# A change to a kernel

A Trainium2 kernel in raw Bass. Each change is traced through the code before it is run; then its result is given, and at the end why.

## The inputs

From the reference program:

~~~python
kernel_name = 'mk_flamingo_gated_d2_seqx_r4_6a0ac6'
~~~

The reference program's inputs, by name, type and shape:

~~~text
x: float32 [8, 512, 256]
ctx_1024: float32 [8, 512, 256]
mask_Bx1xS2_if1: int32 [8, 1, 512]
g_xattn: float32 [2]
g_ffn: float32 [2]
L0_xattn_wq: float32 [256, 256]
L0_xattn_bq: float32 [256]
L0_xattn_wk: float32 [256, 256]
L0_xattn_bk: float32 [256]
L0_xattn_wv: float32 [256, 256]
L0_xattn_bv: float32 [256]
L0_xattn_wo: float32 [256, 256]
L0_xattn_bo: float32 [256]
L0_ffn_wg: float32 [256, 8]
L0_ffn_fc1_w: float32 [8, 1024, 256]
L0_ffn_fc1_b: float32 [8, 1024]
L0_ffn_fc2_w: float32 [8, 1024, 256]
L0_ffn_fc2_b: float32 [8, 256]
L0_ffn_ln_gamma: float32 [256]
L0_ffn_ln_beta: float32 [256]
L1_xattn_q_map: float32 [256, 256]
L1_xattn_k_map: float32 [256, 256]
L1_xattn_v_map: float32 [256, 256]
L1_xattn_output_map: float32 [256, 256]
L1_ffn_weight: float32 [256, 256]
L1_ffn_bias: float32 [256]
~~~

## The kernel

This version passes the check below. Parts that the changes do not touch are left out, as marked.

~~~python
from contextlib import ExitStack
import concourse.bass as bass
from concourse import mybir
F32 = mybir.dt.float32
BF16 = mybir.dt.bfloat16
F32R = mybir.dt.float32r
I32 = mybir.dt.int32
ACT = mybir.ActivationFunctionType
ALU = mybir.AluOpType
AX = mybir.AxisListType
ds = bass.ds
P = 128
B, SEQ, D = 8, 512, 256
TPB = SEQ // P
NT = B * TPB
N = B * SEQ
KD = D // P
H, DH = 16, 16
G, HG = 4, 4
# ... lines 20 to 26 left out
VW = DH + 1
# ... lines 28 to 37 left out
class Values:
    def __init__(self, S, l):
        self.ctx = ExitStack()
        self.rows = self.ctx.enter_context(S.nc.sbuf_tensor(f"values{l}", [P, NT, H, VW], F32))
    def of(self, b):
        return self.rows[:, b * TPB:(b + 1) * TPB, :, 0:DH]
    def count_column(self, e):
        return e.memset(self.rows[:, :, :, DH:VW], 1.0)
def past(value):
    return not isinstance(value, int) or value > 0
def rounds(e, lag, lead=0):
    def run(body):
        for i in range(B + lag):
# ... lines 51 to 70 left out
def build(nc, a, out, stop=99):
    ctx = ExitStack()
    with ctx:
        S = Shared()
        S.nc, S.a, S.out, S.w = nc, a, out, {}
        S.sem = lambda name: ctx.enter_context(nc.semaphore(name))
        S.stage_sems, S.sems_ctx = [], ExitStack()
        def sb(name, shape, dt=F32):
            return ctx.enter_context(nc.sbuf_tensor(name, shape, dt))
# ... lines 80 to 82 left out
        S.X = sb("X", [P, NT, D])
        S.BIG = sb("BIG", [P, NT, D])
        S.ident = sb("ident", [P, P])
        S.identb = sb("identb", [P, P], BF16)
        S.onesb = sb("onesb", [P, P], BF16)
        S.triu = sb("triu", [P, P], BF16)
        S.rank8 = sb("rank8", [P, E])
        S.half = sb("half", [P, TPB])
        S.tg = sb("tg", [P, 4])
        S.w0 = sb("w0", [P, 4, KD, D])
# ... lines 93 to 101 left out
        S.b1T = sb("b1T", [P, E * KF])
        S.idx = sb("idx", [P, 2, NT])
        S.gate = sb("gate", [P, 2, NT])
        S.logit = sb("logit", [P, NT, E])
        S.slot_get = sb("slot_get", [P, SLOTS], I32)
        S.slot_put = sb("slot_put", [P, SLOTS], I32)
        S.amax = sb("amax", [P, B])
        S.wscale, S.wrscale = sb("wscale", [P, 1]), sb("wrscale", [P, 1])
        S.wquant = sb("wquant", [P, KD, D], BF16)
        S.qs = [dram(f"qs{l}", (H, 2, DH, N)) for l in range(2)]
        S.ks = [dram(f"ks{l}", (H, 2, DH, N)) for l in range(2)]
        S.key_centre = [dram(f"key_centre{l}", (8, N)) for l in range(2)]
        S.query_centre = dram("query_centre", (8, SEQ))
        S.outs = [dram(f"outs{l}", (B * G, HG, 32, SEQ)) for l in range(2)]
        S.normed = dram("normed", (N, D))
        S.ytok = dram("ytok", (E * CAP + 2 * N, D))
# ... lines 118 to 135 left out
    S.stage_sems = []
def setup(S):
    nc, a = S.nc, S.a
    ctx, sb, ps, sem = scope(S, "s")
    with ctx:
# ... lines 141 to 148 left out
        pw = [ps(f"pw{j}", [P, KD, KD, P]) for j in range(4)]
        pb = ps("pb", [P, E * KF])
        pv = ps("pv", [P, D])
        S.ld_c, S.ld_x = [sem(f"ld_c{j}") for j in range(2)], [sem(f"ld_x{j}") for j in range(3)]
        S.ld_m, S.ld_small = [sem(f"ld_m{j}") for j in range(2)], sem("ld_small")
# ... lines 154 to 156 left out
        with nc.Block() as block:
# ... lines 158 to 175 left out
            def _(e):
                e.memset(S.ident[:, :], 0.0).then_inc(id0, 1)
                e.memset(S.onesb[:, :], 1.0).then_inc(id0, 1)
                e.memset(S.half[:, :], -0.5).then_inc(idd, 1)
# ... lines 180 to 201 left out
            def _(e):
                e.wait_ge(ld_g, 32)
                e.activation(S.tg[:, :], gl[:, :], ACT.Tanh).then_inc(ev, 1)
                for j, w in enumerate(("wq0", "wk0", "wv0", "wo0")):
                    if past(4 * j + 4):
                        e.wait_ge(tr, 4 * j + 4)
                    e.activation(S.w[w][:, :, :], pw[j][:, :, :, :], ACT.Copy, scale=0.25 if w == "wq0" else 1.0).then_inc(ev, 1)
                e.wait_ge(tr, 17)
                e.activation(S.b1T[:, :], pb[:, :], ACT.Copy).then_inc(ev, 1)
            @block.vector
            def _(e):
# ... lines 213 to 222 left out
                e.tensor_tensor(mparts[:, 1, :], mf[:, 1, :], mparts[:, 0, :], ALU.subtract).then_inc(c.up(), 1)
# ... lines 224 to 242 left out
def load_tokens(S, e, b0, b1, count):
    e.dma_start(S.X[:, b0 * TPB:b1 * TPB, :], S.a["x"][b0:b1, :, :].rearrange("b (t p) c -> p (b t) c", p=P)).then_inc(count, 16)
class Norm:
    def __init__(self, S, sb, sem, n="", sets=2):
        self.S, self.sets = S, sets
# ... lines 248 to 262 left out
    def power(self, e, b, j):
# ... lines 264 to 268 left out
        e.tensor_tensor(self.rstd[j][:, :], self.var[j][:, :], self.S.half[:, :], ALU.pow).then_inc(self.powed, 1)
    def apply(self, e, b, j, src, dst):
# ... lines 271 to 274 left out
        for t in range(TPB):
            e.tensor_scalar(dst[:, t, :], src[:, t, :], self.mv[j][:, t, 0:1], self.rstd[j][:, t:t + 1],
                            ALU.subtract, ALU.mult).then_inc(self.normed, 1)
# ... lines 278 to 298 left out
class Inputs:
    def __init__(self, S, l):
        self.S, self.l, self.ctx = S, l, ExitStack()
# ... lines 302 to 314 left out
    def clear(self, e):
# ... lines 316 to 325 left out
    def load_half(self, e, b):
        if 2 <= b < 2 + 2 * EARLY_GROUPS:
            n, half = (b - 2) // 2, (b - 2) % 2
            e.wait_ge(self.blank[n], 2)
            load_group(self.S, self.l, e, n, self.q[n], self.k[n], self.ld[n], range(half * (LOADS // 2), (half + 1) * (LOADS // 2)))
def load_group(S, l, e, n, q, k, count, which):
    b, g = n // G, n % G
    at = slice(b * SEQ, (b + 1) * SEQ)
    lo, hi = CENTRE
    moves = [(k[lo:hi, :, :], S.key_centre[l][:, at].rearrange("s (o t) -> s o t", o=1).broadcast_to([hi - lo, 2, SEQ])),
             (q[lo:hi, :, :], S.query_centre[:, :].rearrange("s (o t) -> s o t", o=1).broadcast_to([hi - lo, 2, SEQ]))]
    for hh in range(2):
        r, heads = FIRST_ROW[hh], slice(g * HG + hh, (g + 1) * HG, 2)
        moves += [(k[r:r + 2 * DH, :, :], S.ks[l][heads, 0:2, :, at].rearrange("h s d t -> (s d) h t")),
                  (q[r + DH:r + 3 * DH, :, :], S.qs[l][heads, 0:2, :, at].rearrange("h s d t -> (s d) h t")),
                  (k[r + 2 * DH:r + 3 * DH, :, :], S.ks[l][heads, 0, :, at].rearrange("h d t -> d h t")),
                  (q[r:r + DH, :, :], S.qs[l][heads, 0, :, at].rearrange("h d t -> d h t"))]
# ... lines 343 to 349 left out
class Projection:
    def __init__(self, sem, name, dst, full, parts, stored):
        self.name, self.dst, self.full, self.parts, self.stored = name, dst, full, parts, stored
        self.depth = len(parts)
        self.done, self.taken, self.high, self.low = (sem(f"{x}_{name}") for x in ("done", "taken", "high", "low"))
    def cut_high(self, e, b, evictions):
        e.wait_ge(self.taken, (b + 1) * evictions)
        if b >= self.depth:
            e.wait_ge(self.stored[b % self.depth], 64 * (b // self.depth))
        e.activation(self.parts[b % self.depth][HI], self.full[:, :, :], ACT.Copy).then_inc(self.high, 1)
    def cut_low(self, e, b):
        hi, lo = self.parts[b % self.depth]
        e.wait_ge(self.high, b + 1)
        e.tensor_tensor(lo, self.full[:, :, :], hi, ALU.subtract).then_inc(self.low, 1)
# ... lines 364 to 390 left out
def project(S):
    nc, a = S.nc, S.a
    S.values = values = Values(S, 0)
    S.inputs = inputs = Inputs(S, 0)
    ctx, sb, ps, sem = scope(S, "p")
    with ctx:
# ... lines 397 to 405 left out
        pC, pH = ps("pC", [P, KD, SEQ]), ps("pH", [P, KD, SEQ])
        pJ = [ps(f"pJ{j}", [P, KD, SEQ]) for j in range(2)]
        one, counted = sem("one"), sem("counted")
# ... lines 409 to 422 left out
        with nc.Block() as block:
# ... lines 424 to 454 left out
            def _(e):
# ... lines 456 to 471 left out
                for b in range(B):
# ... lines 473 to 476 left out
                    if b:
                        e.wait_ge(q0.taken, b * KD)
# ... lines 479 to 482 left out
                    e.wait_ge(k0.taken, (b + 1) * KD)
# ... lines 484 to 487 left out
            def _(e):
                nb.power(e, 0, 0)
                values.count_column(e).then_inc(counted, 1)
                inputs.clear(e)
# ... lines 492 to 501 left out
            def _(e):
                e.activation(bq4[:, :], S.w["bq"][:, :], ACT.Copy, scale=0.25).then_inc(one, 1)
                e.wait_ge(one, 1)
                for n, j in enumerate(raw):
                    e.activation(w[j][HI], raw[j][:, :, :], ACT.Copy).then_inc(whi, 1)
                def high_context(b):
# ... lines 508 to 510 left out
                    e.activation(cT[HI][:, :, :], pC[:, :, :], ACT.Copy).then_inc(high_c, 1)
                def high_tokens(b):
# ... lines 513 to 515 left out
                    e.activation(hT[HI][:, :, :], pH[:, :, :], ACT.Copy).then_inc(high_h, 1)
                high_context(0)
                for b in range(B):
# ... lines 519 to 523 left out
                    e.activation(values.of(b), by_head(as_tokens(v0_bank(b))), ACT.Copy).then_inc(v_taken, 1)
# ... lines 525 to 527 left out
                    for t in range(KD):
                        e.activation(q0.full[:, t, :], q0_bank(b)[:, t, :], ACT.Identity, bias=bq4[:, t:t + 1]).then_inc(q0.taken, 1)
                    q0.cut_high(e, b, KD)
            @block.vector
            def _(e):
                def mask(b):
                    e.wait_ge(S.ld_m[b % 2], 16 * (b // 2 + 1))
                    if b:
                        e.wait_ge(k0.taken, b * KD)
                    e.tensor_scalar(mb[:, :], mask_buffer(S, b), 0.0, None, ALU.not_equal).then_inc(mke, 1)
                def stats(b):
                    e.wait_ge(S.ld_x[min(b, 2)], 16)
                    nb.stats(e, b, 0, S.X[:, ds(b * TPB, TPB), :])
                def apply(b):
                    if b:
                        e.wait_ge(turned_h, b)
                    nb.apply(e, b, 0, S.X[:, ds(b * TPB, TPB), :], hn)
                def low_context(b):
                    e.wait_ge(high_c, b + 1)
                    e.tensor_tensor(cT[LO][:, :, :], pC[:, :, :], cT[HI][:, :, :], ALU.subtract).then_inc(low_c, 1)
                def low_tokens(b):
                    e.wait_ge(high_h, b + 1)
                    e.tensor_tensor(hT[LO][:, :, :], pH[:, :, :], hT[HI][:, :, :], ALU.subtract).then_inc(low_h, 1)
                stats(0)
                for n, j in enumerate(raw):
                    e.wait_ge(whi, n + 1)
                    e.tensor_tensor(w[j][LO], raw[j][:, :, :], w[j][HI], ALU.subtract).then_inc(wlo, 1)
                low_context(0)
                apply(0)
                mask(0)
                for b in range(B):
                    low_tokens(b)
                    e.wait_ge(mke, b + 1)
                    e.wait_ge(k0.done, b + 1)
                    if b:
                        e.wait_ge(k0.low, b)
                    for t in range(KD):
                        e.scalar_tensor_tensor(out=k0.full[:, t, :], in0=k0_bank(b)[:, t, :], scalar=S.w["bk"][:, t:t + 1],
                                               in1=mb[:, :], op0=ALU.add, op1=ALU.mult).then_inc(k0.taken, 1)
                    if b + 1 < B:
                        stats(b + 1)
                        mask(b + 1)
                        low_context(b + 1)
                        apply(b + 1)
                q0.cut_low(e, B - 1)
def out_rows(S, b, g):
    r, kd = (g % 2) * HALF, g // 2
    return S.BIG[r:r + HALF, b * TPB + kd * KD:b * TPB + (kd + 1) * KD, :].rearrange("p t d -> p (t d)")
def attended(S, b, k, t):
    return S.BIG[:, b * TPB + k * KD:b * TPB + (k + 1) * KD, :].rearrange("p t d -> p (t d)")[:, t * P:(t + 1) * P]
EARLY_BATCHES = 6
EARLY, LATE = range(2)
class Division:
    ROWS = slice(0, EARLY_BATCHES * H), slice(EARLY_BATCHES * H, B * H)
    def __init__(self, S, l):
        self.S, self.ctx = S, ExitStack()
        sb = lambda name, shape, dt=F32: self.ctx.enter_context(S.nc.sbuf_tensor(f"d{l}_{name}", shape, dt))
        self.den, self.rec = sb("den", [P, SEQ]), sb("rec", [P, SEQ])
        self.parts = [sb(f"parts{j}", [P, SEQ], F32R) for j in range(2)]
        self.pick = sb("pick", [P, P, DH], F32R)
        self.back = [S.sem(f"d{l}_back{j}") for j in range(2)]
        self.inverted, self.high, self.low, self.picked, self.spread, self.scaled = (
            S.sem(f"d{l}_{x}") for x in ("inverted", "high", "low", "picked", "spread", "scaled"))
    def make_pick(self, e):
        e.tensor_copy(self.pick[:, :, :], self.S.ident[:, :].rearrange("p (h o) -> p h o", o=1).broadcast_to([P, P, DH])
                      ).then_inc(self.picked, 1)
    def invert(self, e, part):
        batches = (EARLY_BATCHES, B - EARLY_BATCHES)[part]
        e.wait_ge(self.back[part], 2 * 16 * G * batches)
        e.reciprocal(self.rec[self.ROWS[part], :], self.den[self.ROWS[part], :]).then_inc(self.inverted, 1)
    def cut_high(self, e, part):
        e.wait_ge(self.inverted, part + 1)
        e.activation(self.parts[HI][self.ROWS[part], :], self.rec[self.ROWS[part], :], ACT.Copy).then_inc(self.high, 1)
    def cut_low(self, e, part):
        rows = self.ROWS[part]
        e.wait_ge(self.high, part + 1)
        e.tensor_tensor(self.parts[LO][rows, :], self.rec[rows, :], self.parts[HI][rows, :], ALU.subtract).then_inc(self.low, 1)
    def scale(self, e, src, b, k):
        rows = self.S.BIG[:, b * TPB + k * KD:b * TPB + (k + 1) * KD, :].rearrange("p t d -> p (t d)")
        e.wait_ge(self.spread, b * KD + k + 1)
        e.tensor_tensor(rows, rows, src[:, :], ALU.mult).then_inc(self.scaled, 1)
    def spread_rows(self, e, out, b, k):
        if b == 0 and k == 0:
            e.wait_ge(self.picked, 1)
            e.wait_ge(self.low, 1)
        if b == EARLY_BATCHES and k == 0:
            e.wait_ge(self.low, 2)
        rows = self.ROWS[EARLY] if b < EARLY_BATCHES else slice(0, P)
        heads = P // DH
        row = b * H + k * heads
        pick = self.pick[rows, row:row + heads, :].rearrange("p h o -> p (h o)")
        e.matmul(out[:, :], pick, self.parts[HI][rows, :], start=True, stop=False)
        e.matmul(out[:, :], pick, self.parts[LO][rows, :], start=False, stop=True).then_inc(self.spread, 1)
def attention(S, l):
    nc = S.nc
    S.division = division = Division(S, l)
    ctx, sb, ps, sem = scope(S, f"a{l}")
    U = 2 * TPB
# ... lines 626 to 633 stand in the diff
        k = inputs.k + [sb(f"k{j}", [P, 2, SEQ], F32R) for j in range(EARLY_GROUPS, G)]
        v = S.values.rows
        pexp = [inputs.room[:, 2 * t:2 * t + 2, :].rearrange("p a (k t) -> p (a k) t", k=KD) for t in range(TPB)]
        nmax = [sb(f"nmax{j}", [P, COLS]) for j in range(2)]
# ... lines 638 to 645 stand in the diff
            ldw, wred, wvc = sem("ldw"), sem("wred"), sem("wvc")
            wmax, wmaxg, wmaxc, wrec = (sb(x, [P, 1]) for x in ("wmax", "wmaxg", "wmaxc", "wrec"))
        clear = sem("clear")
        blank = [sem(f"blank{j}") for j in range(EARLY_GROUPS, G)]
        ld_first = inputs.ld + [sem(f"ld_first{j}") for j in range(EARLY_GROUPS, G)]
        ld = [sem(f"ld{j}", keep=True) for j in range(G)]
        mrow = [sem(f"mrow{j}") for j in range(G)]
# ... lines 653 to 662 stand in the diff
            else:
                e.wait_ge(ld[n % G], 16 * LOADS * (n // G))
        with nc.Block() as block:
            @block.sync
            def _(e):
                def subtract_maxima(n):
                    j = n % G
                    e.wait_ge(nturned, n + 1)
                    if n >= G:
                        e.wait_ge(scored, (n - G + 1) * U)
                    rows = q[j][MAX_ROWS[0]:MAX_ROWS[1], :, :].bitcast(F32).rearrange("s p (t i c) -> s (p t) i c", i=P // BLOCK, c=BLOCK)
                    for i in range(P // BLOCK):
                        e.dma_start(rows[:, :, i, :], nT[n % 2][i * BLOCK:(i + 1) * BLOCK, :]).then_inc(mrow[j], 16)
                def store_outputs(n):
                    e.wait_ge(taken, n + 1)
                    e.dma_start(S.outs[l][n, :, :, :], osb[n % 2][:, :]).then_inc(oput[n % 2], 16)
                def load_outputs(n):
                    back = division.back[EARLY if n // G < EARLY_BATCHES else LATE]
                    e.wait_ge(oput[n % 2], 16 * (n // 2 + 1))
                    e.dma_start(out_rows(S, n // G, n % G), S.outs[l][n, :, 0:DH, :]).then_inc(back, 16)
                    e.dma_start(division.den[n * HG:(n + 1) * HG, :], S.outs[l][n, :, DH, :]).then_inc(back, 16)
                def load_first(n):
                    e.wait_ge(blank[n - EARLY_GROUPS], 2)
                    load_group(S, l, e, n, q[n], k[n], ld_first[n], range(LOADS))
                load_first(EARLY_GROUPS)
                if l == 1:
                    e.dma_start(S.w["wq0"][:, :, :], S.a["L1_ffn_weight"].rearrange("(t p) c -> p t c", p=P)).then_inc(ldw, 16)
                subtract_maxima(0)
                for n in range(EARLY_GROUPS + 1, G):
                    load_first(n)
                for n in range(NG):
                    if n + 1 < NG:
                        subtract_maxima(n + 1)
                    if n:
                        store_outputs(n - 1)
                    if n >= 2:
                        load_outputs(n - 2)
                store_outputs(NG - 1)
                load_outputs(NG - 2)
                load_outputs(NG - 1)
            @block.gpsimd
            def _(e):
                def load(n):
                    e.wait_ge(scored, (n - G + 1) * U)
                    load_group(S, l, e, n, q[n % G], k[n % G], ld[n % G], range(LOADS))
                for j in range(EARLY_GROUPS, G):
                    for x in (q, k):
                        e.memset(x[j][:, :, :].bitcast(F32), 0.0).then_inc(blank[j - EARLY_GROUPS], 1)
                division.make_pick(e)
# ... lines 712 to 719 stand in the diff
                        x = S.X[:, tiles(n // G), :]
                        e.tensor_tensor(x, x, over_tiles(S.w["bo_b"]), ALU.add).then_inc(added, 1)
                if l == 1:
                    e.wait_ge(wvc, 1)
                    e.partition_all_reduce(wmaxg[:, :], wmax[:, :], P, bass.bass_isa.ReduceOp.max).then_inc(wred, 1)
            @block.tensor
            def _(e):
                def max_unit(m):
                    n, i = m // U, m % U
# ... lines 729 to 795 stand in the diff
                        t, p = i // 2, i % 2
# ... lines 797 to 804 stand in the diff
            @block.vector
            def _(e):
                def reduce(m):
# ... lines 808 to 823 stand in the diff
                    e.transpose(nT[n % 2][:, :], nparts[n % 2][:, :].bitcast(F32)).then_inc(nturned, 1)
                def quantise_weight():
                    w, wv, wm, wa = (S.w[x] for x in ("wq0", "wv0", "wo0", "wk1"))
                    c = Chain(wvc)
                    e.wait_ge(ldw, 16)
                    e.tensor_reduce(wmax[:, :], w[:, :, :], AX.XY, ALU.max, apply_absolute_value=True).then_inc(c.up(), 1)
                    e.wait_ge(wred, 1)
                    e.tensor_scalar(wmaxc[:, :], wmaxg[:, :], 1e-12, None, ALU.max).then_inc(c.up(), 1)
                    e.wait_ge(c.sem, c.k)
                    e.reciprocal(wrec[:, :], wmaxc[:, :]).then_inc(c.up(), 1)
                    e.wait_ge(c.sem, c.k)
                    e.tensor_scalar(S.wscale[:, :], wrec[:, :], FP8_MAX, None, ALU.mult).then_inc(c.up(), 1)
                    e.wait_ge(c.sem, c.k)
                    e.reciprocal(S.wrscale[:, :], S.wscale[:, :]).then_inc(c.up(), 1)
                    e.tensor_scalar(wv[:, :, :], w[:, :, :], S.wscale[:, 0:1], None, ALU.mult).then_inc(c.up(), 1)
                    e.wait_ge(c.sem, c.k)
                    mask_exponent(e, wa[:, :, :], wv[:, :, :]).then_inc(c.up(), 1)
                    e.wait_ge(c.sem, c.k)
                    make_m(e, wm[:, :, :], wa[:, :, :]).then_inc(c.up(), 1)
                    e.wait_ge(c.sem, c.k)
# ... lines 844 to 855 stand in the diff
                division.cut_low(e, EARLY)
def tiles(b):
    return ds(b * TPB, TPB)
def turn(e, S, out, src):
    for k in range(KD):
        for t in range(TPB):
            last = e.transpose(out[:, k, t * P:(t + 1) * P], src[:, t, k * P:(k + 1) * P], S.ident[:, :])
    return last
def apply_weight(e, out, srcT, w):
    for t in range(TPB):
        for k in range(KD):
            last = e.matmul(out[:, t, :], srcT[:, k, t * P:(t + 1) * P], w[:, k, :], start=(k == 0), stop=(k == KD - 1))
    return last
def over_tiles(v, n=TPB):
    return v[:, :].rearrange("p (o d) -> p o d", o=1).broadcast_to([P, n, D])
def output_product(e, S, out, b, w):
    for t in range(TPB):
        for k in range(KD):
            last = e.matmul(out[:, t, :], attended(S, b, k, t), w[:, k, :], start=(k == 0), stop=(k == KD - 1))
    return last
def route(S):
    nc, division = S.nc, S.division
    ctx, sb, ps, sem = scope(S, "r")
    with ctx:
        hT = sb("hT", [P, KD, SEQ])
        nb = Norm(S, sb, sem)
        nb.use_shift(sb, sem)
        pH = ps("pH", [P, KD, SEQ])
        pY = [ps(f"pY{j}", [P, TPB, D]) for j in range(2)]
        pL = ps("pL", [P, TPB, E])
        pD = ps("pD", [P, SEQ])
        zeros, zeroed, cleared = sb("zeros", [P, ZROWS, D]), sem("zeroed"), sem("cleared")
        kept = sem("kept")
        yd, upd, trh, hte, ld, lkept = (sem(x) for x in ("yd", "upd", "trh", "hte", "ld", "lkept"))
        with nc.Block() as block:
            @block.tensor
            def _(e):
                def spread(b, k):
                    if b or k:
                        e.wait_ge(division.scaled, b * KD + k)
                    division.spread_rows(e, pD, b, k)
                def output(b):
                    e.wait_ge(division.scaled, (b + 1) * KD)
                    if b >= 2:
                        e.wait_ge(upd, b - 1)
                    output_product(e, S, pY[b % 2], b, S.w["wo0"]).then_inc(yd, 1)
                def turn_normed(b):
                    nb.wait(e, b)
                    if b:
                        e.wait_ge(hte, b)
                    turn(e, S, pH, S.BIG[:, tiles(b), :]).then_inc(trh, 1)
                def logits(b):
                    e.wait_ge(hte, b + 1)
                    if b:
                        e.wait_ge(lkept, b)
                    apply_weight(e, pL, hT, S.w["wg"]).then_inc(ld, 1)
                for b in range(2):
                    for k in range(KD):
                        spread(b, k)
                output(0)
                spread(2, 0)
                output(1)
                spread(2, 1)
                for b in range(B):
                    if b + 3 < B:
                        spread(b + 3, 0)
                    turn_normed(b)
                    if b + 2 < B:
                        output(b + 2)
                    if b + 3 < B:
                        spread(b + 3, 1)
                    logits(b)
            @block.scalar
            def _(e):
                def take_turned(b):
                    e.wait_ge(trh, b + 1)
                    if b:
                        e.wait_ge(ld, b)
                    e.activation(hT[:, :, :], pH[:, :, :], ACT.Copy).then_inc(hte, 1)
                division.cut_high(e, LATE)
                for b in range(-1, B):
                    if b >= 0:
                        take_turned(b)
                    if b + 1 < B:
                        nb.activate(e, b + 1, S.X[:, tiles(b + 1), :], S.BIG[:, tiles(b + 1), :])
# ... lines 941 to 958 left out
            def _(e):
# ... lines 960 to 963 left out
                for i in range(B + 2):
                    if i < B:
                        x = S.X[:, tiles(i), :]
# ... lines 967 to 985 left out
    S.values.ctx.close()
def place(S):
    nc = S.nc
    ctx, sb, ps, sem = scope(S, "l")
    QUARTERS, QT = 4, NT // 2
    sem = lambda name, keep=True: S.sem(f"l_{name}")
    S.fc = ExpertWeights(S)
    with ctx:
        S.onehot = sb("onehot", [P, 2 * E, NT], BF16)
# ... lines 995 to 998 left out
        sel, keep, at, t2, t3, c0, c1, place_of, key = (sb(x, [P, 2, NT]) for x in (
            "sel", "keep", "at", "t2", "t3", "c0", "c1", "place_of", "key"))
# ... lines 1001 to 1008 left out
        pC, pT = ps("pC", [P, 2 * E, NT]), ps("pT", [P, 2 * E, NT])
        pS = ps("pS", [P, 2, SLOTS])
        mm, ramps, vc, exd, chosen, scaled, marked, built, slotted = (sem(x) for x in (
            "mm", "ramps", "vc", "exd", "chosen", "scaled", "marked", "built", "slotted"))
        with nc.Block() as block:
            @block.tensor
            def _(e):
                e.wait_ge(chosen, 1)
                flat = S.onehot[:, :, :].rearrange("p e t -> p (e t)")
                e.matmul(pC[:, :, :].rearrange("p e t -> p (e t)"), S.triu[:, :], flat, start=True, stop=True).then_inc(mm, 1)
                e.matmul(pT[:, :, :].rearrange("p e t -> p (e t)"), S.onesb[:, :], flat, start=True, stop=True).then_inc(mm, 1)
# ... lines 1020 to 1035 left out
            def _(e):
                e.wait_ge(vc, 2)
                e.activation(ex[:, :, :], less[:, :, :], ACT.Exp).then_inc(exd, 1)
# ... lines 1039 to 1043 left out
            def _(e):
                c = Chain(vc)
                each_expert = lambda v: v.rearrange("p (t o) -> p t o", o=1).broadcast_to([P, NT, E])
                e.tensor_reduce(lmax[:, :], S.logit[:, :, :], AX.X, ALU.max).then_inc(c.up(), 1)
                e.wait_ge(c.sem, c.k)
                e.tensor_tensor(less[:, :, :], S.logit[:, :, :], each_expert(lmax[:, :]), ALU.subtract).then_inc(c.up(), 1)
                e.wait_ge(exd, 1)
                e.tensor_reduce(lsum[:, :], ex[:, :, :], AX.X, ALU.add).then_inc(c.up(), 1)
# ... lines 1052 to 1056 left out
                for kk in range(2):
                    e.tensor_reduce(top[:, kk, :], score[:, :, :], AX.X, ALU.max).then_inc(c.up(), 1)
# ... lines 1059 to 1064 left out
                    e.tensor_reduce(topr[:, kk, :], rank[:, :, :], AX.X, ALU.max).then_inc(c.up(), 1)
# ... lines 1066 to 1086 left out
                e.wait_ge(mm, 2)
# ... lines 1088 to 1096 left out
                e.tensor_tensor(loc[:, :, :], src[:, :, :], tot[:, :, :], ALU.subtract).then_inc(c.up(), 1)
# ... lines 1098 to 1105 left out
                for kk in range(2):
                    e.tensor_reduce(sel[:, kk, :], loc[:, kk * E:(kk + 1) * E, :].rearrange("p x t -> p t x"), AX.X, ALU.add).then_inc(c.up(), 1)
                e.wait_ge(c.sem, c.k)
                e.tensor_scalar(at[:, :, :], sel[:, :, :], -1.0, None, ALU.add).then_inc(c.up(), 1)
                e.wait_ge(c.sem, c.k)
                e.tensor_scalar(t2[:, :, :], at[:, :, :], 1.0 / P, -(P - 1) / (2.0 * P), ALU.mult, ALU.add).then_inc(c.up(), 1)
                e.tensor_scalar(keep[:, :, :], at[:, :, :], float(CAP), None, ALU.is_lt).then_inc(c.up(), 1)
# ... lines 1113 to 1117 left out
                e.scalar_tensor_tensor(out=c0[:, :, :], in0=c1[:, :, :], scalar=-float(P), in1=at[:, :, :],
# ... lines 1119 to 1175 left out
    S.sems_ctx = ExitStack()
class ExpertWeights:
    GROUPS = 4
    def __init__(self, S):
        self.S, self.ctx = S, ExitStack()
# ... lines 1181 to 1208 left out
    def take_fc1(self, e, n, x, w):
# ... lines 1210 to 1212 left out
        cut(e, self.w1T[x][HI][:, k, j0 * P:(j0 + 4) * P], self.w1T[x][LO][:, k, j0 * P:(j0 + 4) * P],
            self.pw[w % 2][:, :, :], self.wte, 2 * m)
    def take_fc1_high(self, e, n, x, w):
# ... lines 1216 to 1219 left out
        e.activation(self.w1T[x][HI][:, k, j0 * P:(j0 + 4) * P], self.pw[w % 2][:, :, :], ACT.Copy).then_inc(self.wte, 1)
    def take_fc1_low(self, e, n, x, w):
        m, k, j0 = n * self.GROUPS + w, w // 2, (w % 2) * 4
        e.wait_ge(self.wte, 2 * m + 1)
        e.tensor_tensor(self.w1T[x][LO][:, k, j0 * P:(j0 + 4) * P], self.pw[w % 2][:, :, :],
                        self.w1T[x][HI][:, k, j0 * P:(j0 + 4) * P], ALU.subtract).then_inc(self.wte, 1)
    def cut_fc2_high(self, e, n, x, w):
        m, at = n * self.GROUPS + w, slice(2 * w, 2 * w + 2)
# ... lines 1228 to 1231 left out
        e.activation(self.w2[x][HI][:, at, :], self.raw2[:, at, :], ACT.Copy).then_inc(self.w2e, 1)
    def cut_fc2_low(self, e, n, x, w):
        m, at = n * self.GROUPS + w, slice(2 * w, 2 * w + 2)
        e.wait_ge(self.w2e, 2 * m + 1)
        e.tensor_tensor(self.w2[x][LO][:, at, :], self.raw2[:, at, :], self.w2[x][HI][:, at, :], ALU.subtract).then_inc(self.w2e, 1)
    def cut_fc2(self, e, n, x, w):
# ... lines 1238 to 1240 left out
        at = slice(2 * w, 2 * w + 2)
        cut(e, self.w2[x][HI][:, at, :], self.w2[x][LO][:, at, :], self.raw2[:, at, :], self.w2e,
            2 * (n * self.GROUPS + w))
def cut(e, hi, lo, src, count, before):
# ... lines 1245 to 1247 left out
    e.tensor_tensor(lo, src, hi, ALU.subtract).then_inc(count, 1)
def experts(S):
    nc, a = S.nc, S.a
    ctx, sb, ps, sem = scope(S, "e")
    with ctx:
# ... lines 1253 to 1259 left out
        pX = ps("pX", [P, KD, CHUNK])
        pH = [ps(f"pH{j}", [P, 2, CHUNK]) for j in range(KF // 2)]
        pY = ps("pY", [P, 2, D])
# ... lines 1263 to 1266 left out
        S.yst = yst = [sem(f"yst{j}", keep=True) for j in range(2)]
# ... lines 1268 to 1277 left out
        with nc.Block() as block:
# ... lines 1279 to 1296 left out
            def _(e):
# ... lines 1298 to 1306 left out
                def body(e, i, last):
                    for x in range(2):
                        n = i * 2 + x
                        for ch in range(NCH):
# ... lines 1311 to 1317 left out
                            for q in range(HQ):
                                if past((m - 1) * HQ + q + 1):
                                    e.wait_ge(act, (m - 1) * HQ + q + 1)
                                for f in (2 * q, 2 * q + 1):
                                    for k in range(KD):
                                        for n_pass, (pl, pr) in enumerate(PASSES):
                                            mm = e.matmul(pH[q][:, f % 2, :], w1T[x][pl][:, k, f * P:(f + 1) * P],
                                                          rowsT[j][pr][:, k, :], start=(k == 0 and n_pass == 0),
                                                          stop=(k == KD - 1 and n_pass == 2))
                                mm.then_inc(up, 1)
# ... lines 1328 to 1336 left out
                            for t in range(2):
                                for f in range(KF):
# ... lines 1339 to 1341 left out
                                    for n_pass, (pl, pr) in enumerate(PASSES):
                                        mm = e.matmul(pY[:, t, :], hid[pl][:, f, t * P:(t + 1) * P], w2[x][pr][:, f, :],
                                                      start=(f == 0 and n_pass == 0), stop=(f == KF - 1 and n_pass == 2))
                            mm.then_inc(down, 1)
# ... lines 1346 to 1348 left out
            def _(e):
                def body(e, i, last):
                    for x in range(2):
                        n = i * 2 + x
                        for ch in range(NCH):
                            m = n * NCH + ch
                            for q in range(HQ):
# ... lines 1356 to 1369 left out
                                e.activation(hid[HI][:, 2 * q:2 * q + 2, :], full[q % 2][:, :, :], ACT.Copy).then_inc(hi, 1)
                pairs(body)(e)
            @block.vector
            def _(e):
                def take_rows(m, j):
                    if past(m + 1):
                        e.wait_ge(trr, m + 1)
                    cut(e, rowsT[j][HI][:, :, :], rowsT[j][LO][:, :, :], pX[:, :, :], rte, 2 * m)
                def body(e, i, last):
                    for x in range(2):
                        n = i * 2 + x
                        for ch in range(NCH):
# ... lines 1382 to 1384 left out
                            for q in range(HQ):
# ... lines 1386 to 1388 left out
                                e.tensor_tensor(hid[LO][:, 2 * q:2 * q + 2, :], full[q % 2][:, :, :],
                                                hid[HI][:, 2 * q:2 * q + 2, :], ALU.subtract).then_inc(lo, 1)
# ... lines 1391 to 1407 left out
            def _(e):
# ... lines 1409 to 1415 left out
                for m in range(E * NCH):
# ... lines 1417 to 1419 left out
                    if m < B:
                        x = S.X[:, tiles(m), :]
# ... lines 1422 to 1433 left out
def combine(S):
    nc = S.nc
    S.values = values = Values(S, 1)
    S.inputs = inputs = Inputs(S, 1)
    ctx, sb, ps, sem = scope(S, "c")
    with ctx:
# ... lines 1440 to 1448 left out
        pH, pQ = ps("pH", [P, KD, SEQ]), ps("pQ", [P, KD, SEQ])
        pC, pK = ps("pC", [P, KD, SEQ]), ps("pK", [P, KD, SEQ])
# ... lines 1451 to 1458 left out
        with nc.Block() as block:
            @block.gpsimd
            def _(e):
# ... lines 1462 to 1479 left out
                values.count_column(e).then_inc(counted, 1)
                inputs.clear(e)
# ... lines 1482 to 1493 left out
            def _(e):
                def low_queries(b):
                    hi, lo = q1[b % 2]
                    e.wait_ge(q_high, b + 1)
                    e.scalar_tensor_tensor(out=lo, in0=pQ[:, :, :], scalar=0.25, in1=hi,
                                           op0=ALU.mult, op1=ALU.subtract).then_inc(q_low, 1)
                for b in range(B):
                    x, acc = S.X[:, tiles(b), :], S.BIG[:, tiles(b), :]
# ... lines 1502 to 1510 left out
                    for t in range(TPB):
                        e.scalar_tensor_tensor(out=acc[:, t, :], in0=acc[:, t, :], scalar=nb1.mv[0][:, t, 0:1],
                                               in1=S.w["gamma_b"][:, :], op0=ALU.subtract, op1=ALU.mult).then_inc(centred, 1)
# ... lines 1514 to 1527 left out
            def _(e):
# ... lines 1529 to 1538 left out
                def values_of(b):
                    e.wait_ge(k1.taken, b + 1)
# ... lines 1541 to 1565 left out
            def _(e):
                def take_context(b):
# ... lines 1568 to 1570 left out
                    e.activation(cT[b % 2][:, :, :], pC[:, :, :], ACT.Copy).then_inc(taken_c, 1)
                def take_keys(b):
# ... lines 1573 to 1575 left out
                    e.activation(k1.full[:, :, :], pK[:, :, :], ACT.Copy).then_inc(k1.taken, 1)
                    k1.cut_high(e, b, 1)
                def take_values(b):
                    e.wait_ge(v_done, b + 1)
                    e.activation(values.of(b), by_head(as_tokens(pK)), ACT.Copy).then_inc(v_taken, 1)
                def normalise(b):
# ... lines 1582 to 1584 left out
                    for t in range(TPB):
                        e.activation(hn[:, t, :], S.X[:, b * TPB + t, :], ACT.Identity, bias=shift[b % 2][:, t:t + 1],
                                     scale=nb2.rstd[b % 2][:, t:t + 1]).then_inc(nb2.normed, 1)
                def take_turned(b):
# ... lines 1589 to 1591 left out
                    e.activation(hT[:, :, :], pH[:, :, :], ACT.Copy).then_inc(hte, 1)
                def high_queries(b):
# ... lines 1594 to 1596 left out
                    e.activation(q1[b % 2][HI], pQ[:, :, :], ACT.Copy, scale=0.25).then_inc(q_high, 1)
# ... lines 1598 to 1637 left out
def merge(S):
    nc, division = S.nc, S.division
    ctx, sb, ps, sem = scope(S, "m")
    with ctx:
        nb = Norm(S, sb, sem)
        nb.use_shift(sb, sem)
        pY = [ps(f"pY{j}", [P, TPB, D]) for j in range(2)]
        pD = [ps(f"pD{j}", [P, SEQ]) for j in range(KD)]
        pW = ps("pW", [P, KD, D], BF16)
        yd, upd, maxed, wtr, wte = (sem(x) for x in ("yd", "upd", "maxed", "wtr", "wte"))
        with nc.Block() as block:
# ... lines 1649 to 1670 left out
            def _(e):
                e.wait_ge(wtr, 1)
                e.activation(quantised_weight(S), pW[:, :, :], ACT.Copy).then_inc(wte, 1)
                division.cut_high(e, LATE)
                for b in range(B):
                    nb.activate(e, b, S.X[:, tiles(b), :], S.BIG[:, tiles(b), :])
# ... lines 1677 to 1681 left out
            def _(e):
# ... lines 1683 to 1685 left out
                def update(b):
                    x = S.X[:, tiles(b), :]
# ... lines 1688 to 1694 left out
                def greatest(b):
                    nb.wait(e, b)
                    e.tensor_reduce(S.amax[:, b:b + 1], S.BIG[:, tiles(b), :], AX.XY, ALU.max,
                                    apply_absolute_value=True).then_inc(maxed, 1)
# ... lines 1699 to 1712 left out
    S.values.ctx.close()
MAGIC = 1.5 * 2.0 ** 20
LEAST = 2.0 ** -6 * MAGIC
def quantise(S):
    nc = S.nc
    ctx, sb, ps, sem = scope(S, "q")
    with ctx:
# ... lines 1720 to 1731 left out
        pV = ps("pV", [P, KD, SEQ], BF16)
        pA, pB = ps("pA", [1, P]), ps("pB", [P, 1])
        pY = [ps(f"pY{j}", [P, TPB, D]) for j in range(2)]
# ... lines 1735 to 1739 left out
        with nc.Block() as block:
# ... lines 1741 to 1754 left out
            def _(e):
                def scale_rows(b):
                    if b >= 3:
                        e.wait_ge(added, b - 2)
                    e.activation(v[b % 3][:, :, :], S.BIG[:, tiles(b), :], ACT.Copy, scale=scale[:, 0:1]).then_inc(scaled, 1)
# ... lines 1760 to 1762 left out
                def take_turned(b):
# ... lines 1764 to 1766 left out
                    e.activation(vqT[b % 2][:, :, :], pV[:, :, :], ACT.Copy).then_inc(vte, 1)
# ... lines 1768 to 1809 left out
            def _(e):
# ... lines 1811 to 1815 left out
                def round_off(b):
# ... lines 1817 to 1825 left out
                    e.scalar_tensor_tensor(out=vq[j][:, :, :], in0=big[j][:, :, :], scalar=LEAST, in1=m[j][:, :, :],
                                           op0=ALU.subtract, op1=ALU.subtract).then_inc(rounded, 1)
                def output(b):
# ... lines 1829 to 1831 left out
                    e.scalar_tensor_tensor(out=o[b % 2][:, :, :], in0=pY[b % 2][:, :, :], scalar=inv[:, 0:1], in1=S.X[:, tiles(b), :],
                                           op0=ALU.mult, op1=ALU.add).then_inc(fin, 1)
                c = Chain(factored)
                e.tensor_reduce(am[:, :], S.amax[:, :], AX.X, ALU.max).then_inc(c.up(), 1)
                e.wait_ge(turned, 1)
                e.tensor_reduce(top[:, :], pA[:, :], AX.X, ALU.max).then_inc(c.up(), 1)
# ... lines 1838 to 1857 left out
                e.tensor_tensor(rest1[:, :], lift[:, :], lift1[:, :], ALU.subtract).then_inc(c.up(), 1)
# ... lines 1859 to 1862 left out
                e.tensor_tensor(rest2[:, :], rest1[:, :], lift2[:, :], ALU.subtract).then_inc(c.up(), 1)
# ... lines 1864 to 1893 left out
~~~

## The check

Each version is built for the chip and then run in the instruction-level simulator with its race detector on. The run must end, and the outputs must be finite and agree with the reference within bounds. A version can fail by a data race, a semaphore race, a deadlock, NaN or inf, wrong values, a read of memory that it has not written, or a refusal by the build. The simulator fills memory that was never written with NaN and refuses most reads of bytes that still belong to an earlier tile. The race detector takes semaphore waits and drains, with what follows from them, as order. Queue order serves between TensorE's matmuls and transposes, except in the row-tile case below; on another engine it does not order a compute instruction's write after an earlier compute instruction's read, whatever the distance. It also counts as data races, when nothing orders them, two engines on one PSUM bank and 32-partition quadrant, reads included; two matmuls from different row tiles of one tiling mode into one bank and quadrant; and two Pool instructions in which different Q7 cores both read or both write the same 16 partitions, the cores being counted from each operand's start partition. A wait on an engine's compute instruction covers its earlier compute instructions. Most reads of SBUF or PSUM bytes last written under another tensor's name are refused, padding included.

## Change 1, to the kernel above

~~~diff
--- before.py
+++ after.py
@@ -626,8 +626,8 @@
     NG = B * G
     COLS = HG * TPB
     BLOCK = 32
-    AHEAD = 2 * U - 2
-    PAIRED = NG * U - AHEAD
+    AHEAD = 2 * U
+    LAG = ((4, 0), (5, 1), (5, 2), (6, 3), (7, 4), (8, 5), (9, 6), (10, 7))
     with ctx:
         inputs = S.inputs
         q = inputs.q + [sb(f"q{j}", [P, 2, SEQ], F32R) for j in range(EARLY_GROUPS, G)]
@@ -638,8 +638,9 @@
         nparts = [sb(f"nparts{j}", [P, 2 * COLS], F32R) for j in range(2)]
         nT = [sb(f"nT{j}", [P, BLOCK]) for j in range(2)]
         osb = [sb(f"osb{j}", [P, SEQ]) for j in range(2)]
-        ring = [ps(f"ring{j}", [P, 2, SEQ]) for j in range(3)]
-        pout = [ps(f"pout{j}", [P, SEQ]) for j in range(2)]
+        scores = [ps(f"scores{j}", [P, 2, SEQ]) for j in range(2)]
+        tops = [ps(f"tops{j}", [P, SEQ]) for j in range(3)]
+        pout = ps("pout", [P, SEQ])
         if l == 0:
             biased, added = sem("biased"), sem("added")
         else:
@@ -653,10 +654,6 @@
         maxed, reduced, cut, nturned = (sem(x) for x in ("maxed", "reduced", "cut", "nturned"))
         scored, exped, summed, taken = (sem(x) for x in ("scored", "exped", "summed", "taken"))
         oput = [sem(f"oput{j}") for j in range(2)]
-        def max_bank(m):
-            return ring[(m if m < AHEAD else AHEAD + 2 * (m - AHEAD)) % 3]
-        def score_bank(s):
-            return ring[(AHEAD + 1 + 2 * s if s < PAIRED else AHEAD + PAIRED + s) % 3]
         def loaded(e, n):
             if n < G:
                 e.wait_ge(ld_first[n], 16 * LOADS)
@@ -712,8 +709,21 @@
                 if l == 0:
                     e.tensor_scalar(S.w["bo_b"][:, :], S.w["bo_b"][:, :], S.tg[:, 0:1], None, ALU.mult).then_inc(biased, 1)
                     e.wait_ge(biased, 1)
+                def cut_maxima(n):
+                    halves = nparts[n % 2][:, :].rearrange("p (x s c) -> p x s c", x=2, s=2)
+                    whole = nmax[n % 2][:, :].rearrange("p (x c) -> p x c", x=2)
+                    e.wait_ge(reduced, 2 * (n + 1) * U)
+                    if n >= 2:
+                        e.wait_ge(nturned, n - 1)
+                    e.tensor_copy(halves[:, :, 0, :], whole).then_inc(cut, 1)
+                    e.wait_ge(cut, 2 * n + 1)
+                    e.tensor_tensor(halves[:, :, 1, :], whole, halves[:, :, 0, :], ALU.subtract).then_inc(cut, 1)
+                cut_maxima(0)
+                cut_maxima(1)
                 inputs.wait_stored(e)
                 for n in range(NG):
+                    if n + 2 < NG:
+                        cut_maxima(n + 2)
                     if n + G < NG:
                         load(n + G)
                     if l == 0 and n % G == 1:
@@ -729,67 +739,52 @@
                     j, t, p = n % G, i // 2, i % 2
                     if i == 0:
                         loaded(e, n)
+                    if m >= 2:
+                        e.wait_ge(reduced, 2 * m - 1)
                     for hh in range(2):
                         at = slice(HALF * hh, HALF * (hh + 1))
-                        mm = e.matmul(max_bank(m)[:, hh, :], q[j][at, p, t * P:(t + 1) * P], k[j][at, p, :],
-                                      start=True, stop=True)
-                    mm.then_inc(maxed, 1)
-                def score_unit(n, i):
+                        e.matmul(tops[(2 * m + hh) % 3][:, :], q[j][at, p, t * P:(t + 1) * P], k[j][at, p, :],
+                                 start=True, stop=True).then_inc(maxed, 1)
+                def score_unit(s):
+                    n, i = s // U, s % U
                     j, t, p = n % G, i // 2, i % 2
                     if i == 0:
                         e.wait_ge(mrow[j], 16 * (P // BLOCK) * (n // G + 1))
+                    if s >= 2:
+                        e.wait_ge(exped, s - 1)
                     for hh in range(2):
                         at = slice(HALF * hh, HALF * (hh + 1))
-                        mm = e.matmul(score_bank(n * U + i)[:, hh, :], k[j][at, p, t * P:(t + 1) * P], q[j][at, p, :],
+                        mm = e.matmul(scores[s % 2][:, hh, :], k[j][at, p, t * P:(t + 1) * P], q[j][at, p, :],
                                       start=True, stop=True)
                     mm.then_inc(scored, 1)
-                def values(n, t, half):
-                    b, g = n // G, n % G
-                    if t == 0 and half == 0:
-                        if n >= 2:
-                            e.wait_ge(taken, n - 1)
+                def values(n, c):
+                    b, g, t, half = n // G, n % G, c // 2, c % 2
+                    if c == 0 and n:
+                        e.wait_ge(taken, n)
                     e.wait_ge(exped, n * U + 2 * t + 2)
                     at = slice(half * D, (half + 1) * D)
                     for h in range(HG):
-                        mm = e.matmul(pout[n % 2][32 * h:32 * h + VW, at], v[:, b * TPB + t, g * HG + h, :], pexp[t][:, h, at],
+                        mm = e.matmul(pout[32 * h:32 * h + VW, at], v[:, b * TPB + t, g * HG + h, :], pexp[t][:, h, at],
                                       start=(t == 0 and half == 0), stop=(t == TPB - 1 and half == 1))
                     mm.then_inc(summed, 1)
                 for m in range(AHEAD):
-                    if m >= 3:
-                        e.wait_ge(reduced, m - 2)
                     max_unit(m)
-                e.wait_ge(clear, 2)
-                e.wait_ge(reduced, AHEAD - 2)
-                max_unit(AHEAD)
-                for n in range(NG):
-                    for i in range(U):
-                        s = n * U + i
-                        if s < PAIRED:
-                            e.wait_ge(reduced, AHEAD + s)
-                        elif s == PAIRED + 1:
-                            e.wait_ge(reduced, NG * U)
-                        else:
-                            e.wait_ge(exped, s - 1 if s == PAIRED else s - 2)
-                        score_unit(n, i)
-                        if s + 1 < PAIRED:
-                            if s == 0:
-                                e.wait_ge(reduced, AHEAD)
-                            else:
-                                e.wait_ge(exped, s)
-                            max_unit(AHEAD + s + 1)
-                        if i >= 3:
-                            values(n, (i - 3) // 2, (i - 3) % 2)
-                        elif n:
-                            values(n - 1, (i + U - 3) // 2, (i + U - 3) % 2)
-                for i in range(U - 3, U):
-                    values(NG - 1, i // 2, i % 2)
+                e.wait_ge(clear, 1)
+                for s in range(NG * U + U):
+                    if s < NG * U:
+                        score_unit(s)
+                    if AHEAD + s < NG * U:
+                        max_unit(AHEAD + s)
+                    for lag, c in LAG:
+                        if (s - lag) % U == 0 and 0 <= (s - lag) // U < NG:
+                            values((s - lag) // U, c)
             @block.scalar
             def _(e):
                 def take_outputs(n):
                     e.wait_ge(summed, (n + 1) * U)
                     if n >= 2:
                         e.wait_ge(oput[n % 2], 16 * (n // 2))
-                    e.activation(osb[n % 2][:, :], pout[n % 2][:, :], ACT.Copy).then_inc(taken, 1)
+                    e.activation(osb[n % 2][:, :], pout[:, :], ACT.Copy).then_inc(taken, 1)
                 inputs.wait_stored(e)
                 for n in range(NG):
                     for i in range(U):
@@ -797,8 +792,8 @@
                         e.wait_ge(scored, n * U + i + 1)
                         if p == 0 and n:
                             e.wait_ge(summed, (n - 1) * U + 2 * t + 2)
-                        e.activation(pexp[t][:, 2 * p:2 * p + 2, :], score_bank(n * U + i)[:, :, :], ACT.Exp).then_inc(exped, 1)
-                        if i == 3 and n:
+                        e.activation(pexp[t][:, 2 * p:2 * p + 2, :], scores[i % 2][:, :, :], ACT.Exp).then_inc(exped, 1)
+                        if i == 2 and n:
                             take_outputs(n - 1)
                 division.cut_high(e, EARLY)
                 take_outputs(NG - 1)
@@ -808,16 +803,11 @@
                     n, t, p = m // U, m % U // 2, m % 2
                     if m % U == 0 and n >= 2:
                         e.wait_ge(cut, 2 * (n - 1))
-                    e.wait_ge(maxed, m + 1)
-                    e.tensor_reduce(nmax[n % 2][:, :].rearrange("p (x y t) -> p x y t", x=2, y=2)[:, :, p, t],
-                                    max_bank(m)[:, :, :], AX.X, ALU.max, negate=True).then_inc(reduced, 1)
+                    columns = nmax[n % 2][:, :].rearrange("p (x y t) -> p x y t", x=2, y=2)
+                    for hh in range(2):
+                        e.wait_ge(maxed, 2 * m + hh + 1)
+                        e.tensor_reduce(columns[:, hh, p, t:t + 1], tops[(2 * m + hh) % 3][:, :], AX.X, ALU.max, negate=True).then_inc(reduced, 1)
                 def turn_maxima(n):
-                    halves = nparts[n % 2][:, :].rearrange("p (x s c) -> p x s c", x=2, s=2)
-                    whole = nmax[n % 2][:, :].rearrange("p (x c) -> p x c", x=2)
-                    e.wait_ge(reduced, (n + 1) * U)
-                    e.tensor_copy(halves[:, :, 0, :], whole).then_inc(cut, 1)
-                    e.wait_ge(cut, 2 * n + 1)
-                    e.tensor_tensor(halves[:, :, 1, :], whole, halves[:, :, 0, :], ALU.subtract).then_inc(cut, 1)
                     if n >= 2:
                         e.wait_ge(mrow[(n - 2) % G], 16 * (P // BLOCK) * ((n - 2) // G + 1))
                     e.wait_ge(cut, 2 * n + 2)
@@ -844,12 +834,12 @@
                     e.tensor_tensor(wa[:, :, :], wv[:, :, :], wm[:, :, :], ALU.add).then_inc(c.up(), 1)
                     e.wait_ge(c.sem, c.k)
                     e.tensor_tensor(S.wquant[:, :, :], wa[:, :, :], wm[:, :, :], ALU.subtract).then_inc(c.up(), 1)
+                e.memset(pout[:, :], 0.0).then_inc(clear, 1)
                 for m in range(NG * U):
                     reduce(m)
-                    if m < 2:
-                        e.memset(pout[m][:, :], 0.0).then_inc(clear, 1)
-                    if m % U == U - 1:
-                        turn_maxima(m // U)
+                    if m and m % U == 0:
+                        turn_maxima(m // U - 1)
+                turn_maxima(NG - 1)
                 if l == 1:
                     quantise_weight()
                 division.invert(e, EARLY)
~~~

### Trace

1. Hunks in order.
 - Constants: AHEAD goes from 14 to 16. PAIRED is removed and LAG is added.
 - PSUM: three two-bank `ring` tensors and two `pout` become `scores` (2 of two banks), `tops` (3 of one bank) and a single `pout`.
 - `max_bank` and `score_bank` are removed.
 - Pool: `cut_maxima` is added, working on nparts, nmax, `cut`, `reduced` and `nturned`.
 - TensorE: `max_unit` rotates over `tops` per half and increments `maxed` twice. `score_unit(s)` uses `scores[s % 2]`. `values(n, c)` follows LAG. `clear` is awaited at 1.
 - ScalarE: it reads `scores[i % 2]` and `pout`, with take_outputs at i == 2.
 - VectorE: each unit has two reduces. The cuts leave `turn_maxima`, which now runs one group late. There is one memset of pout.

2. PSUM space. A [P, 2, SEQ] fp32 tensor is 4 KiB per partition, so two banks. scores take 4, tops 3 and pout 1, which makes 8 banks. Before it was 6 + 2 = 8. It fits.

3. Rotation of `tops`. The write is `e.matmul(tops[(2 * m + hh) % 3][:, :], ...)`, and the reader is `e.tensor_reduce(..., tops[(2 * m + hh) % 3][:, :], ...)` after `e.wait_ge(maxed, 2 * m + hh + 1)`. Call x = 2m + hh. Write x reuses the bank of x − 3, so it needs reduced >= x − 2.
 - m=0: x=0 goes to tops[0], x=1 to tops[1]. Neither has an earlier user.
 - m=1: x=2 goes to tops[2], which is free. x=3 goes to tops[0], used by x=0, so reduced >= 1 is needed.
 - m=2: x=4 to tops[1] needs 2, x=5 to tops[2] needs 3. The code waits for 2m−1 = 3, which is enough.
 - m=20: x=40 needs 38, x=41 needs 39. The wait is 39, enough.
 - m=255: x=511 needs 509, and the wait is 509.

4. Is there any wait in front of x=3? The guard is `if m >= 2: e.wait_ge(reduced, 2 * m - 1)`, so m=1 skips it. The only other wait in `max_unit` is `loaded(e, n)` under `i == 0`. For m=1, i is 1, so that is skipped too. The calls come from `for m in range(AHEAD): max_unit(m)` with nothing in between, and `e.wait_ge(clear, 1)` comes after that loop. TensorE therefore issues x=0, 1, 2, 3 back to back. VectorE starts reduce x=0 on tops[0] once maxed reaches 1, while TensorE is on x=1 to 3. No semaphore leads from that reduce to matmul x=3, so a VectorE read and a TensorE write of the same 512 columns in one bank are unordered.

5. Could another edge order them? The printed waits before m=1 concern group 0's load only. That load happens before x=0 and carries nothing from a reduce, which itself comes after x=0. No edge can exist. The PSUM page of the Trainium skill says this pairing on one bank and quadrant collides, and the check counts it.

6. Between the matmuls x=0 and x=3: the first contracts partitions `slice(0, 64)` and the second `slice(64, 128)`, which are different row tiles, both into tops[0]. Queue order does not serve across row tiles of one tiling mode in one bank and quadrant, so this pair is unordered as well. For m >= 2 the previous user of the bank is ordered through its reduce.

7. `scores`: score_unit(s) for s >= 2 waits exped >= s−1, which is the exp of s−2. The reader uses `scores[i % 2]`. U = 8 is even, so i % 2 equals s % 2. The two halves hh lie in separate banks. Closed by that wait.

8. `pout`, one buffer. values(n, 0) waits taken >= n. For n=1 it comes at s=12. ScalarE takes output 0 after exp s=10, with summed >= 8. Chunk 7 of group 0 is at s=10. score_unit(12) needs exped 11, which is the exp of s=10, issued before the take. No cycle. The chunk order in LAG rises: lags 4,5,5,6,7,8,9,10. The last group ends at 248+10 = 258, below 264. Chunk 0 has start=True per head in separate quadrants, and the others have start=False. The memset of pout precedes the first values through `clear` at 1.

9. `pexp` reuse: exp of t with p == 0 waits summed (n−1)·8+2t+2. For t=1 (i=2) that is chunk 3, at lag 7 of the previous group. For t=3 (i=6) it is chunk 7, at lag 10, which is i=2. Both come earlier in the TensorE queue than a score that would need them, so no deadlock arises. The values reads wait exped n·8+2t+2. For t=3 that is 8 exps, at lag 9, after score lag 7 was issued.

10. `cut_maxima`: the wait is reduced >= 2(n+1)·8. For n=0 it is 16 and for n=1 it is 32, all within the first 16 units. For n=2 it is 48, units up to 23, issued at s=7. Is `load(4)` behind it a cycle? load(4) serves max_unit(32) at s=16, so no. score_unit(0) needs mrow[0], hence turn_maxima(0) after reduce(8), hence cut 2, all from the first 16 units. turn_maxima(1) follows reduce(16), issued at s=0 before score_unit(8). nmax reuse waits cut 2(n−1), which is the pair of group n−2, and nparts reuse waits nturned n−1. All operands are SBUF, legal for Pool. The second cut reads the first after `cut` 2n+1.

11. The remaining reduce output `columns[:, hh, p, t:t+1]` is [P, 1] from a [P, 512] input, which is legal. The build shows no obstacle.

12. Weighing: the later structure holds together in its counts and shows no cycle. The first trip does not. At m=1, hh=1, tops[0] is overwritten with no wait on reduced >= 1, on every schedule unordered against the reduce of x=0 and against matmul x=0. It is met within the first four matmuls of the attention stage, before any value could be compared. The forecast is a data race on the PSUM bank of tops[0].

Verdict before the run: it fails with a data race (chance of passing: 3 in 100).

### Result

The version failed with a data race.

~~~text
PsumBankConflict: PSUM bank conflict (core 0): PE WRITE(a0_tops0) and the earlier PE WRITE(a0_tops0) both use PSUM bank 4, partitions 0-31, and nothing orders them: the earlier instruction is PE instruction #532 and engine PE is only synchronized with PE instructions through #531. PSUM collision: two Tensor Engine matmuls from different row tiles (stationary operands at SBUF partitions 0 and 64, tiling mode 64x128) write the same PSUM bank quadrant (partitions 0-127 and 0-127) without ordering. The PE array runs different row tiles of one tiling mode concurrently; on trn2 this is NRT error 1004 (PSUM_COLLISION) at 4 or more fp32 columns per matmul and silently wrong sums at 1-2 columns.
Prior Instruction I-2248 :  PE Matmult wait:S[i0_ld0]>=160 out=[dt.float32@a0_tops0_set:[[512, 128], [1, 512]]] in=[dt.float32r@i0_k0_set:[[1024, 64], [1, 512]], dt.float32r@i0_q0_set:[[1024, 64], [1, 128]]] start_tensor_calc=True stop_tensor_calc=True tile_size=(64, 128) tile_position=(0, 0)  update:S[a0_maxed]++1
Current Instruction I-2251 :  PE Matmult out=[dt.float32@a0_tops0_set:[[512, 128], [1, 512]]] in=[dt.float32r@i0_k0_set+66048:[[1024, 64], [1, 512]], dt.float32r@i0_q0_set+66048:[[1024, 64], [1, 128]]] start_tensor_calc=True stop_tensor_calc=True tile_size=(64, 128) tile_position=(64, 0)  update:S[a0_maxed]++1
~~~

## Trying a fix

Steps 3, 4 and 6 found this fault. PE instruction #532 is the hh = 0 matmul of unit 0 at row tile (0, 0); I-2251, at (64, 0), is the hh = 1 matmul of unit 1. Both use `a0_tops0`, bank 4. Lowering the guard to m = 1 supplies reduced >= 1.

~~~diff
--- before.py
+++ after.py
@@ -740,5 +740,5 @@
                     if i == 0:
                         loaded(e, n)
-                    if m >= 2:
+                    if m:
                         e.wait_ge(reduced, 2 * m - 1)
                     for hh in range(2):
~~~

Unit 1 now waits for the reduce of x = 0, which itself waits for that matmul, so both unordered pairs on `tops[0]` close. That reduce needs only maxed >= 1 and follows the memset of `pout`, so no cycle arises. Later units keep their counts and no PSUM is added. The remaining risk is a fault that the early stop hid, in the cuts moved to Pool or the single `pout`; their recounted waits hold. Chance of passing: 85 in 100.

The patched version passed the check.

The run confirms that the one guard was enough for the check to pass, though not on a chip. The patch cures the fault, since unit 1 now waits for the reduce that empties `tops[0]`. The wait stands before the `hh` loop, so it also holds x = 2, whose slot `tops[2]` is free. A wait of `reduced` >= 1 between the halves would leave x = 2 free and still order x = 3 (not run). No run tested the other hunks alone.

## Why change 1 failed

The deciding rule is the check's: two matmuls from different row tiles of one tiling mode may not write one PSUM bank and quadrant unordered, and queue order does not serve there. The old ring rotated per unit over three slots, and its waits began with `if m >= 3:`, the first reuse. On a chip, the PSUM page of the Trainium skill gives error 1004 for such writes at 4 or more columns, and these have 512 (not run).

The trace in hindsight. The forecast before the first run was right. Steps 3, 4 and 6 decided it and hold. Step 9 is false in "that is chunk 3, at lag 7": LAG has `(6, 3)`, so chunk 3 comes at lag 6. Its absence of deadlock is unaffected, as the exp in question is at s=10 and the chunk at s=6. Step 1 is false in "which now runs one group late": `turn_maxima(m // U - 1)` runs after the first unit of the next group, one unit later than before, as step 10 counts it with reduce(8); the last group's turn still follows that group's last reduce. The patched version keeps the other hunks and passes, which fits the closings of steps 7 to 10 on `scores`, `pout`, `pexp` and `cut_maxima`.

To carry over. When a PSUM rotation changes from per unit to per half, number the single writes and check the first reuse of each slot against the loop's start guard. TensorE queue order covers neither two writes to one bank and quadrant of a slot from different row tiles of one tiling mode nor another engine's read of the slot before its reuse.
